# A change to a kernel

A Trainium2 kernel in Tile. Each change is traced through the code before it is run; then its result is given, and at the end why.

## The inputs

From the reference program:

~~~python
kernel_name = 'mk_xattn_seq_d4_seqx_r4_e0be34'
~~~

The reference program's inputs, by name, type and shape:

~~~text
x: float32 [16, 100, 256]
ctx_1024: float32 [16, 361, 256]
L0_xattn_sa_q_W: float32 [256, 256]
L0_xattn_sa_q_b: float32 [256]
L0_xattn_sa_k_W: float32 [256, 256]
L0_xattn_sa_k_b: float32 [256]
L0_xattn_sa_v_W: float32 [256, 256]
L0_xattn_sa_v_b: float32 [256]
L0_xattn_ca_q_W: float32 [256, 256]
L0_xattn_ca_q_b: float32 [256]
L0_xattn_ca_k_W: float32 [256, 256]
L0_xattn_ca_k_b: float32 [256]
L0_xattn_ca_v_W: float32 [256, 256]
L0_xattn_ca_v_b: float32 [256]
L0_xattn_m_Wq: float32 [16, 16, 256]
L0_xattn_m_bq: float32 [16, 16]
L0_xattn_m_Wk: float32 [16, 16, 256]
L0_xattn_m_bk: float32 [16, 16]
L0_xattn_m_Wv: float32 [16, 16, 256]
L0_xattn_m_bv: float32 [16, 16]
L0_xattn_m_Wo: float32 [256, 256]
L0_xattn_m_bo: float32 [256]
L0_xattn_c_Wq: float32 [16, 16, 256]
L0_xattn_c_bq: float32 [16, 16]
L0_xattn_c_Wk: float32 [16, 16, 256]
L0_xattn_c_bk: float32 [16, 16]
L0_xattn_c_Wv: float32 [16, 16, 256]
L0_xattn_c_bv: float32 [16, 16]
L0_xattn_c_Wo: float32 [256, 256]
L0_xattn_c_bo: float32 [256]
L0_xattn_ff_W1: float32 [1024, 256]
L0_xattn_ff_b1: float32 [1024]
L0_xattn_ff_W2: float32 [256, 1024]
L0_xattn_ff_b2: float32 [256]
L0_xattn_ln1_g: float32 [256]
L0_xattn_ln1_b: float32 [256]
L0_xattn_ln2_g: float32 [256]
L0_xattn_ln2_b: float32 [256]
L0_xattn_ln3_g: float32 [256]
L0_xattn_ln3_b: float32 [256]
L1_xattn_sa_wq: float32 [256, 256]
L1_xattn_sa_wk: float32 [256, 256]
L1_xattn_sa_wv: float32 [256, 256]
L1_xattn_sa_wo: float32 [256, 256]
L1_xattn_samlp_wg: float32 [256, 1024]
L1_xattn_samlp_wu: float32 [256, 1024]
L1_xattn_samlp_wd: float32 [1024, 256]
L1_xattn_ca_wq: float32 [256, 256]
L1_xattn_ca_wk: float32 [256, 256]
L1_xattn_ca_wv: float32 [256, 256]
L1_xattn_ca_wo: float32 [256, 256]
L1_xattn_camlp_wg: float32 [256, 1024]
L1_xattn_camlp_wu: float32 [256, 1024]
L1_xattn_camlp_wd: float32 [1024, 256]
L2_xattn_norm1_scale: float32 [256]
L2_xattn_norm2_scale: float32 [256]
L2_xattn_Wq: float32 [256, 256]
L2_xattn_bq: float32 [256]
L2_xattn_Wk: float32 [256, 256]
L2_xattn_bk: float32 [256]
L2_xattn_Wv: float32 [256, 256]
L2_xattn_bv: float32 [256]
L2_xattn_Wz: float32 [256, 256]
L2_xattn_bz: float32 [256]
L2_xattn_Wgz: float32 [256, 256]
L2_xattn_bgz: float32 [256]
L2_xattn_Wgh: float32 [256, 256]
L2_xattn_bgh: float32 [256]
L2_xattn_Wg1: float32 [256, 64]
L2_xattn_bg1: float32 [64]
L2_xattn_Wg2: float32 [64, 256]
L2_xattn_bg2: float32 [256]
L2_xattn_Wgc1: float32 [256, 64]
L2_xattn_bgc1: float32 [64]
L2_xattn_Wgc2: float32 [64, 256]
L2_xattn_bgc2: float32 [256]
L2_xattn_Awq: float32 [256, 256]
L2_xattn_abq: float32 [256]
L2_xattn_Awk: float32 [256, 256]
L2_xattn_abk: float32 [256]
L2_xattn_Awv: float32 [256, 256]
L2_xattn_abv: float32 [256]
L2_xattn_Awo: float32 [256, 256]
L2_xattn_abo: float32 [256]
L2_xattn_Wf1: float32 [256, 1024]
L2_xattn_bf1: float32 [1024]
L2_xattn_Wf2: float32 [1024, 256]
L2_xattn_bf2: float32 [256]
L3_xattn_trans_W: float32 [512, 256]
L3_xattn_trans_b: float32 [256]
~~~

## The kernel

This version passes the check below. Parts that the changes do not touch are left out, as marked.

~~~python
import math
from contextlib import ExitStack, contextmanager
import concourse.bass as bass
import concourse.tile as tile
from concourse import mybir
from concourse.masks import make_identity
from concourse._compat import with_exitstack
F32 = mybir.dt.float32
F32R = mybir.dt.float32r
BF16 = mybir.dt.bfloat16
AF = mybir.ActivationFunctionType
ALU = mybir.AluOpType
AX = mybir.AxisListType
PSUM = bass.MemoryType.PSUM
DRAM = bass.MemoryType.DRAM
P = 128
NB, S, T, D = 16, 100, 361, 256
TC, NTC = 121, 3
TP = TC * NTC
TE = T + 1
TX = 364
FF = 1024
NG, GB = 4, 4
GT = GB * S
# ... lines 25 to 39 left out
def tile_chain(ctx: ExitStack, tc: tile.TileContext, a: dict, out: bass.AP):
    nc = tc.nc
    ctx.enter_context(tc.manual_schedule(engines={mybir.EngineType.PE}))
    const = ctx.enter_context(tc.tile_pool(name="const", bufs=1))
    small = ctx.enter_context(tc.tile_pool(name="small", bufs=4))
# ... lines 45 to 47 left out
    tmp = ctx.enter_context(tc.tile_pool(name="tmp", bufs=3))
    att = ctx.enter_context(tc.tile_pool(name="att", bufs=2))
    with tc.tile_pool(name="warm", bufs=1, space=PSUM) as wps, tc.tile_pool(name="warm_s", bufs=1) as wsb:
# ... lines 51 to 53 left out
        for _ in range(8):
# ... lines 55 to 57 left out
    def vcol(name, c, rows=P):
        k = VCOL[name] + c
        return vec[:rows, k : k + 1]
    def vspan(name, n, rows=P):
# ... lines 62 to 65 left out
    for g in range(NG):
        xs.append(const.tile([P, 2, GT], F32, name=f"x{g}"))
    def load_x(g):
        nc.sync.dma_start(xs[g], xT[:, :, g * GT : (g + 1) * GT])
    ident = const.tile([P, P], F32, name="ident")
# ... lines 71 to 84 left out
    sel4 = tmp.tile([P, 4], F32, tag="t1", name="sel4")
# ... lines 86 to 100 left out
    pexp = [const.tile([S, 4 * S], F32, name=f"P{i}") for i in range(6)]
# ... lines 102 to 108 left out
    def turn(key, of):
        turns[key] = turns.get(key, -1) + 1
        return of[turns[key] % len(of)]
    def wide(v):
        return bass.AP(tensor=v.tensor, offset=v.offset, ap=[list(v.ap[0]), [64, 8], [48, 2], [1, 16]])
    made = [0]
    class Flow:
# ... lines 116 to 119 left out
        def front(self, key, gen):
            self.q.insert(0, (key, gen))
        def step(self, k=0):
# ... lines 123 to 132 left out
        def fill(self, n=1):
            for _ in range(n):
                k = 0
                while k < len(self.q):
                    if not self.free(k):
                        k += 1
                        continue
                    before = made[0]
                    r = self.step(k)
                    if made[0] != before:
                        break
                    if r and r != "end":
                        k += 1
        def need(self, key):
            while key not in self.got:
                k = next(k for k, (o, _) in enumerate(self.q) if o == key)
                if not self.free(k):
                    k = next(i for i, (o, _) in enumerate(self.q) if o[0] != "kv" and o[1] == key[1])
                self.step(k)
            return self.got.pop(key)
# ... lines 153 to 155 left out
    flow = Flow()
# ... lines 157 to 165 left out
    def look_up(out_, in_, func, among=("ln", "gelu", "gelut", "silu"), **kw):
        if table["set"] not in (among if func == AF.Exp else SETS) or func not in SETS[table["set"]][1]:
            table["set"] = next(n for n in among if func in SETS[n][1])
            load = nc.scalar.preload_act_table_set(SETS[table["set"]][0]).ins
            for i in table["used"][-16:]:
                tc.add_manual_dep(load, i.name, NOSYNC, reason="table")
            table["load"], table["used"] = load, []
        with tc.issue_after(table["load"]):
            table["used"].append(nc.scalar.activation(out_, in_, func, **kw).ins)
    NPT = 6
    def clear_pads():
        for t in pexp:
            nc.gpsimd.memset(t[:, T:TP], 0.0)
    REST = "rest"
    def mm(dst, ps):
        made[0] += 1
        n = len(ps)
        for i, (l, r) in enumerate(ps):
            nc.tensor.matmul(dst, lhsT=l, rhs=r, start=i == 0, stop=i == n - 1)
    def mm3(dst, ps, first=True, last=True):
# ... lines 186 to 190 left out
        for i, (l, r) in enumerate(ms):
# ... lines 192 to 194 left out
    def split(hi, lo, src, fast=False):
        nc.vector.tensor_copy(hi, src)
        if fast:
            nc.vector.tensor_tensor(lo, src, hi, ALU.subtract)
        else:
            nc.gpsimd.tensor_tensor(lo, src, hi, ALU.subtract)
    def split_ps(hi, lo, src, bias=None, scale=None):
        if bias is not None:
            nc.scalar.activation(hi, src, AF.Identity, bias=bias)
            nc.vector.scalar_tensor_tensor(lo, src, bias, hi, ALU.add, ALU.subtract)
        else:
# ... lines 206 to 211 stand in the diff
        t = pair()
        for c in range(2):
            split(t[:, 0, c, :], t[:, 1, c, :], x[:, c, :], fast or c == 0)
        return t
    def gcols(t):
        return lambda k: part(t, k, slice(None))
    flip = [0]
    def unit_tile(wp):
        return wp.tile([P, 2, 2, D], F32R, tag="w", name="w")
    def stage_tile(n):
        return stage.tile([P, 2, TX], F32, tag="raw", name="raw")[:, :, :n]
    def load_raw(view):
        raw = stage_tile(D)
        nc.sync.dma_start(raw, view.rearrange("(c p) n -> p c n", p=P))
        return raw
    def unit(wp, view, scale=None, t=None):
        raw = load_raw(view)
        t = unit_tile(wp) if t is None else t
        flip[0] ^= 1
        s = 1.0 if scale is None else scale
        if flip[0]:
            nc.scalar.activation(t[:, 0], raw, AF.Copy, scale=s)
        elif scale is None:
            nc.vector.tensor_copy(t[:, 0], raw)
        else:
            nc.vector.tensor_scalar(t[:, 0], raw, s, None, ALU.mult)
        if scale is None:
            nc.gpsimd.tensor_tensor(t[:, 1], raw, t[:, 0], ALU.subtract)
        else:
            nc.vector.scalar_tensor_tensor(t[:, 1], raw, s, t[:, 0], ALU.mult, ALU.subtract)
# ... lines 242 to 244 left out
    def units_down(wp, name, scale=None):
# ... lines 246 to 248 left out
    def fuse(ps, t, left, right, n=D, at=0, scale=None):
        for ci in range(2):
            b = ps.tile([P, 512], F32, tag="mm", name="fuse_ps")
            mm(b[:, :n], [(left[:, k, ci * P : (ci + 1) * P], right[:, k, :n]) for k in range(2)])
            split_ps(t[:, 0, ci, at : at + n], t[:, 1, ci, at : at + n], b[:, :n], scale=scale)
    def fuse_bias(ps, dst, w, v, add, chunks, rows=P, at=0):
        b = ps.tile([P, 512], F32, tag="mm", name="fuseb_ps")
# ... lines 256 to 258 left out
    def linear(ps, w, x, to, tag="mm"):
# ... lines 260 to 280 left out
        for _ in gen:
# ... lines 282 to 288 left out
        v = ps.tile([P, 512], F32, tag="mm", name="var_ps")
        mm(v[:, :GT], [(ones, sq[:, 0, :])])
        r = tmp.tile([P, GT], F32, tag="t1", name="rstd")
        look_up(r, v[:, :GT], AF.Ln, bias=eps)
        look_up(r, r, AF.Exp, scale=-0.5)
        yield
        return r, sq
    def layernorm(ps, x, gname, bname):
        xa = tmp.tile([P, GT], F32, tag="t1", name="xa")
        nc.vector.tensor_tensor(xa, x[:, 0, :], x[:, 1, :], ALU.add)
        yield REST
        m = ps.tile([P, 512], F32, tag="mm", name="mean_ps")
        mm(m[:, :GT], [(ones, xa)])
        xc = tmp.tile([P, 2, GT], F32, tag="t3", name="xc")
        for c in range(2):
            nc.vector.tensor_tensor(xc[:, c, :], x[:, c, :], m[:, :GT], ALU.subtract)
        yield
        rstd, _ = yield from rstd_of(ps, xc, eps5)
        for c in range(2):
            nc.vector.scalar_tensor_tensor(xc[:, c, :], xc[:, c, :], vcol(gname, c), rstd, ALU.mult, ALU.mult)
            nc.gpsimd.tensor_scalar(x[:, c, :], xc[:, c, :], vcol(bname, c), None, ALU.add)
            yield
    def rmsnorm(ps, x, sname):
        rstd, n = yield from rstd_of(ps, x, eps6)
        t = pair()
        for c in range(2):
            nc.vector.scalar_tensor_tensor(n[:, c, :], x[:, c, :], vcol(sname, c), rstd, ALU.mult, ALU.mult)
            split(t[:, 0, c, :], t[:, 1, c, :], n[:, c, :], fast=c == 0)
        yield
        return t
    def to_dram(src, n, tag):
        dr = dram.tile([2, D, n], F32, tag=tag, name=tag)
        nc.sync.dma_start(
            dr.rearrange("l (c p) t -> p (l c) t", p=P), src[:, :, :, :n].rearrange("p a b t -> p (a b) t").bitcast(F32)
        )
        return dr
# ... lines 325 to 331 stand in the diff
    def project_two(ps, w, x, bias):
        t = twos[0].tile([P, 2, 2, 2, GT], F32R, tag="two", name="two")
        def to(c, b):
            f = tmp.tile([P, GT], F32, tag="t1", name="f2")
            nc.scalar.activation(f, b, AF.Identity, bias=bias(c))
# ... lines 337 to 343 stand in the diff
        e = D // nh
        rs = small.tile([S, nh, 1], F32, tag="rs", name="rs")
        nc.vector.reciprocal(rs[:, :, 0], sums[:, :nh])
        rx = att.tile([S, nh, e], F32, tag="rx", name="rx")
        (nc.vector if nh == 8 else nc.gpsimd).tensor_copy(rx, rs.to_broadcast([S, nh, e]))
        rf = rx.rearrange("p h e -> p (h e)")
        for _ in range(rests):
            yield REST
        tp = ps.tile([P, 512], F32, tag="mm", name="rT_ps")
        made[0] += 1
        for c in range(2):
            nc.tensor.transpose(tp[:, c * S : (c + 1) * S], rf[:, c * P : (c + 1) * P], ident[:S, :S])
# ... lines 356 to 368 stand in the diff
        return [list(range(4 * u, 4 * u + 4)) for u in range(nh // 4)]
    def place(h, nh):
        if nh == 16:
            c, i, j = h // 8, h % 2, (h % 8) // 2
            return c, slice(32 * j, 32 * j + 32), slice(32 * h, 32 * h + 32), i == 0, i == 1
# ... lines 374 to 380 stand in the diff
            return
# ... lines 382 to 411 stand in the diff
                if bl == 0:
                    q[g] = flow.need(("q", g))
                    q[g, "o"] = pair(name="oP")
                    if g + 1 < NG:
                        flow.put(("q", g + 1), pro(g + 1))
                    elif after is not None:
                        after()
                kv[b] = flow.need(("kv", b))
# ... lines 420 to 470 stand in the diff
        for b in range(NB):
            raw = stage_tile(TX)
# ... lines 473 to 479 stand in the diff
        cx = att.tile([P, 2, 2, TX], F32R, tag="cx", name="cx")
        nc.sync.dma_start(
            cx.bitcast(F32), cparts[b].rearrange("l (c p) t -> p l c t", p=P)
        )
        return cx
    def context_kv(ps, b, wk, wv, kbias, nh, free):
        cx = load_context(b)
        yield REST
        t = pair("kc", att, "kc")
# ... lines 489 to 495 stand in the diff
        va = turn("va", vals) if nh == 16 else turn("va4", vals4)
        for c in range(NTC):
            q = ps.tile([P, 512], F32, tag="mm", name="v_ps")
# ... lines 499 to 505 stand in the diff
                yield
        return t, va
    PRODUCTS = ((0, 0), (0, 1), (1, 0))
    def score(e):
        def run(q, bl, k, hs, scs):
            sl = slice(bl * S, (bl + 1) * S)
            by_chunk = {}
            for h, sc in zip(hs, scs):
                by_chunk.setdefault(h * e // P, []).append((h, sc))
            for c, some in by_chunk.items():
                for n, (lq, lk) in enumerate(PRODUCTS):
                    for h, sc in some:
                        at = h * e % P
                        if e == 16:
                            r = slice(at // 32 * 32, at // 32 * 32 + 32)
                            lhs = q[r, lq, c, h % 2, sl]
                        else:
                            r = slice(at, at + e)
                            lhs = q[r, lq, c, sl]
                        nc.tensor.matmul(sc[:S, :TE], lhsT=lhs, rhs=k[r, lk, c, :TE], start=n == 0, stop=n == 2)
        return run
    def self_phase(ps, nh, pro, w, score, epi, mask=None, beside=None, after=None, started=False):
        banks = [[2 * j, 2 * j + 1, 2 * j + 8, 2 * j + 9] for j in range(4)] if nh == 16 else [[0, 2], [1, 3]]
        ng = len(banks) // 2
        m = len(banks[0])
        seq = [(b, u) for b in range(NB) for u in range(ng)]
        N = len(seq)
        q, outs, va, piece, pts = {}, {}, {}, {}, {}
        def soft(n):
            b, u = seq[n]
            g, bl = b // GB, b % GB
            if u == 0:
                if bl == 0:
                    q[g] = flow.need(("q", g))
                    q[g, "o"] = pair(name="oP")
                    if g + 1 < NG:
                        flow.front(("q", g + 1), pro(g + 1))
                    elif after is not None:
                        after()
            scs = [ps.tile([P, 512], F32, tag="sc", name="sc") for _ in range(2)]
            if mask is not None:
                for sc in scs:
                    nc.tensor.matmul(
                        sc[:S, : m * S], lhsT=identr, rhs=mask.rearrange("p a s -> p (a s)"), start=True, stop=False
                    )
            score(q[g], bl, u, scs)
            for j, sc in enumerate(scs):
                hs = banks[2 * u + j]
                s3 = sc[:S, : m * S].rearrange("p (a s) -> p a s", a=m)
                nm = small.tile([S, 4], F32, tag="nm", name="nm", bufs=6)
                nc.vector.tensor_reduce(nm[:, :m], s3, AX.X, ALU.max, negate=True)
                pts[n, j] = pt = turn("P", pexp)
                if turn("whole", (0, 0, 1)):
                    nc.vector.tensor_tensor(
                        pt[:, : m * S].rearrange("p (a s) -> p a s", a=m), s3,
                        nm[:, :m].unsqueeze(2).to_broadcast([S, m, S]), ALU.add,
                    )
                    look_up(pt[:, : m * S], pt[:, : m * S], AF.Exp)
                else:
                    for i in range(m):
                        look_up(
                            pt[:, i * S : (i + 1) * S], sc[:S, i * S : (i + 1) * S], AF.Exp, bias=nm[:, i : i + 1]
                        )
        def turned(n, j):
            b, u = seq[n]
            pt = pts.pop((n, j))
            tp = ps.tile([P, 512], F32, tag="tp", name="pT_ps")
# ... lines 573 to 579 stand in the diff
            g, bl = b // GB, b % GB
            o = ps.tile([P, 512], F32, tag="o", name="o_ps")
            units = head_units(nh)
            half = len(units) // 2 or 1
            for us in (units[:half], units[half:]):
                for hs in us:
                    values(o, hs, nh, va[b], S, lambda k, i: piece[b, hs[i]], 1)
                for hs in us:
                    for h in hs:
                        c, r, cols, new, end = place(h, nh)
                        nc.tensor.matmul(
                            o[r, (2 + c) * S : (3 + c) * S], lhsT=cnt16[h % 2] if nh == 16 else cnt64,
# ... lines 592 to 607 stand in the diff
            else:
# ... lines 609 to 629 stand in the diff
        nj = FF // D
        flow.front(("x", 0), pro(0))
        acc = {}
        def down(g, j, hp):
            if j == 0:
                acc[g] = [ps.tile([P, 512], F32, tag="tp", name="down_ps") for _ in range(2)]
            for c in range(2):
                mm3(
                    acc[g][c][:, :GT], [(wcols(w2[j], kk, c), part(hp, kk, slice(None))) for kk in range(2)],
                    first=j == 0, last=j == nj - 1,
                )
            if j == nj - 1:
                x = xs[g]
                for c, b in enumerate(acc.pop(g)):
                    if b2 is None:
                        nc.vector.tensor_tensor(x[:, c, :], b[:, :GT], x[:, c, :], ALU.add)
                    else:
                        nc.vector.scalar_tensor_tensor(
                            x[:, c, :], b[:, :GT], vcol(b2, c), x[:, c, :], ALU.add, ALU.add
                        )
                if done is not None:
                    done(g)
        before = None
        for g in range(NG):
            X = flow.need(("x", g))
            if g + 1 < NG:
                flow.put(("x", g + 1), pro(g + 1))
            for j in range(nj):
                hp = pair(name="hp")
                for kk in range(2):
                    h = tmp.tile([P, GT], F32, tag="t1", name="hid")
# ... lines 661 to 672 left out
            b = ps.tile([P, 512], F32, tag="sc", name="up_ps")
# ... lines 674 to 680 left out
                b = ps.tile([P, 512], F32, tag="sc", name="up_ps")
# ... lines 682 to 686 left out
    class Ps:
        wide = True
        two = False
        def __init__(self):
            self.p = {
                t: ctx.enter_context(tc.tile_pool(name=f"ps_{t}", bufs=n, space=PSUM))
                for t, n in (("sc", 4), ("sx", 1), ("tp", 1), ("mm", 1), ("o", 1))
            }
        def tile(self, shape, dt, tag, name):
            if tag == "tp" and self.wide:
                tag = turn("tp", ("tp", "sx"))
            if tag == "mm" and self.two:
                tag = turn("mm", ("mm", "o"))
            return self.p[tag].tile(shape, dt, tag=tag, name=name)
    ps = Ps()
    st_lw = ExitStack()
    with ExitStack() as st:
# ... lines 704 to 706 left out
        twos.append(st_first.enter_context(tc.tile_pool(name="twos", bufs=2)))
# ... lines 708 to 710 left out
        def attention0(pre, m, at, w, bs, raws):
            for i, x in enumerate("qkv"):
                raw, nxt = next(raws), next(raws)
# ... lines 714 to 722 left out
            raw = next(raws)
# ... lines 724 to 746 left out
        def pro_s0(g):
            X = split_x(xs[g])
# ... lines 749 to 751 left out
        def score0(q, bl, u, scs):
            _, q, k = q
            sl = slice(bl * S, (bl + 1) * S)
# ... lines 755 to 767 left out
        def pro_c0(g):
            X = split_x(xs[g])
            yield REST
            return (yield from project_two(ps, wc["q"], gcols(X), bc["q"]))
        def epi_c0(g, oP):
            yield REST
            yield from out_residual(ps, wc["o"], oP, xs[g], bc["o"])
            yield from layernorm(ps, xs[g], "ln2_g", "ln2_b")
        def beside():
# ... lines 777 to 781 left out
            for _ in range(8):
# ... lines 783 to 786 left out
        ps.two = True
        for n in (0, 0, 2, 1):
            next(first)
            next(first)
            flow.fill(n)
        flow.fill()
        ps.two = False
        opened = []
        def kv_c0(b, free):
            return context_kv(ps, b, wc["k"], wc["v"], bc["k"], 16, free)
        def first_c0():
            flow.put(("q", 0), pro_c0(0))
# ... lines 799 to 808 stand in the diff
        w2 = units_down(wx, "L0_ff_W2T")
        wu = units_up(wp, "L1_samlp_wu")
        def attention1(pre):
            return [unit(lw, a[f"L1_{pre}_w{x}"], 0.125 if x == "q" else None) for x in "qkvo"]
        def pro_s1(g):
            yield from layernorm(ps, xs[g], "ln3_g", "ln3_b")
            X = split_x(xs[g])
            yield REST
            q = yield from project(ps, wq, gcols(X), pool=(lq, "lq"))
            k = yield from project(ps, wk, gcols(X))
            return X, q, k
        def epi1(w):
            def epi(g, oP):
                yield REST
                yield from out_residual(ps, w, oP, xs[g], None)
            return epi
        wq, wk, wv, wo = attention1("sa")
        ff_phase(
            ps, split_gen, gelu_up(ps, AF.Gelu, w1, "ff_b1"), w2, "ff_b2",
            after=lambda: flow.put(("q", 0), pro_s1(0)),
        )
        def score1(Xqk, bl, u, scs):
            _, q, k = Xqk
            sl = slice(bl * S, (bl + 1) * S)
            for c in range(2):
                for n, (lq, lk) in enumerate(PRODUCTS):
                    for j, sc in enumerate(scs):
                        r = slice(64 * j, 64 * j + 64)
                        nc.tensor.matmul(
# ... lines 838 to 846 stand in the diff
            yield REST
            return (yield from project(ps, wq1, gcols(X), pool=(lq, "lq")))
        def kv_c1(b, free):
            return context_kv(ps, b, wk1, wv1, None, 4, free)
        def first_c1():
            flow.put(("q", 0), pro_c1(0))
            flow.put(("kv", 0), kv_c1(0, lambda: True))
        ff_phase(ps, split_gen, swiglu_up(ps, wg, wu), wd, None, after=first_c1)
# ... lines 855 to 861 stand in the diff
        half2 = sw[:, 9:13]
        made2 = {}
        def prepare2():
            wz, wzz, wqh, wv1 = (unit_tile(lw) for _ in range(4))
            small_w = pair("lq", lq, "small_w").rearrange("p l k t -> p (l k t)")
            wg1 = small_w[:, : 4 * P].rearrange("p (l k n) -> p l k n", l=2, k=2)
            wg2 = small_w[:, 4 * P : 8 * P].rearrange("p (l n) -> p l n", l=2)
            made2.update(wz=wz, wzz=wzz, wqh=wqh, wv1=wv1, wg1=wg1, wg2=wg2)
            for i, (wn, w1n, bn, b1n) in enumerate((("WzT", "Wg1", "bz", "bg1"), ("WkT", "Wgc1", "bk", "bgc1"))):
                raw = load_raw(a[f"L2_{wn}"])
# ... lines 872 to 876 left out
                fuse(ps, wg1, raw, nxt, 64, 64 * i)
                fuse_bias(ps, bg1, nxt, lambda k: vcol(bn, k), vspan(b1n, 1)[64 * i : 64 * i + 64], 1, 64, 64 * i)
                yield
                if i == 0:
                    fuse(ps, wzz, raw, wgz)
                    fuse_bias(ps, bgz, wgz, lambda k: vcol("bz", k), vspan("bgz", 2), 2)
                    nc.vector.tensor_tensor(bgz, bgz, vspan("bgh", 2), ALU.add)
                    yield
            unit(None, a["L2_Wz"], 0.5, wz)
            nc.vector.tensor_scalar(bz, vspan("bz", 2), 0.5, None, ALU.mult)
            g2raw = stage_tile(D)[:, 0, :]
            nc.sync.dma_start(g2raw[:64], a["L2_Wg2"])
            nc.sync.dma_start(g2raw[64:], a["L2_Wgc2"])
            split(wg2[:, 0, :], wg2[:, 1, :], g2raw)
            nc.vector.tensor_scalar(half2[:, 0:2], vspan("bg2", 2), 0.5, None, ALU.mult)
            nc.vector.tensor_scalar(half2[:, 2:4], vspan("bgc2", 2), 0.5, None, ALU.mult)
            yield REST
            raw, nxt = load_raw(a["L2_WqT"]), load_raw(a["L2_Awq"])
# ... lines 895 to 912 left out
    with ExitStack() as st2:
        l2 = st2.enter_context(tc.tile_pool(name="l2", bufs=1, reuse_waits="tile"))
        zt = l2.tile([P, 2, NB, S], F32, name="zt")
        gt = l2.tile([P, 2, NB, S], F32, name="gt")
        ht = l2.tile([P, 2, NB, S], F32, name="ht")
# ... lines 918 to 923 left out
        def prep(g):
            xg = gcols(Xs[g])
            b = ps.tile([P, 512], F32, tag="mm", name="g1_ps")
            mm3(b[:, :GT], [(part(wg1, k, slice(None)), xg(k)) for k in range(2)])
            h = tmp.tile([P, GT], F32, tag="t1", name="gh")
# ... lines 929 to 936 left out
            yield from linear(
                ps, wzz, xg,
                lambda c, b: nc.vector.tensor_scalar(grp(ht, c, g), b, bgz[:, c : c + 1], None, ALU.add), "sc",
            )
            for c in range(2):
                cs = slice(c * P, (c + 1) * P)
                bs = [ps.tile([P, 512], F32, tag="sc", name="g2_ps") for _ in range(2)]
                for n, (lw_, lh) in enumerate(PRODUCTS):
                    for i in range(2):
                        r = slice(64 * i, 64 * i + 64)
                        nc.tensor.matmul(
                            bs[i][:, :GT], lhsT=wg2[r, lw_, cs], rhs=hp[r, lh, :], start=n == 0, stop=n == 2
# ... lines 949 to 951 left out
                for i in range(2):
                    t = tmp.tile([P, GT], F32, tag="t1", name="th")
                    look_up(t, bs[i][:, :GT], AF.Tanh, bias=half2[:, 2 * i + c : 2 * i + c + 1], scale=0.5)
                    ts.append(t)
                nc.vector.tensor_scalar(ts[1], ts[1], 1.0, 0.25, ALU.add, ALU.mult)
                nc.vector.scalar_tensor_tensor(ts[0], ts[0], 1.0, ts[1], ALU.add, ALU.mult)
                nc.vector.tensor_scalar(ts[0], ts[0], 1e-6, 1.0 - 1e-6, ALU.max, ALU.min)
                nc.vector.tensor_scalar(grp(gt, c, g), ts[0], 0.5, None, ALU.add)
                yield
        while any(o[0] == "n" for o, _ in flow.q):
            flow.fill()
        Xs += [flow.need(("n", g)) for g in range(NG)]
        for g in range(NG):
            flow.put(("p", g), prep(g))
        flow.drain()
        for g in range(NG):
# ... lines 968 to 994 stand in the diff
                nc.gpsimd.tensor_tensor(ht[:, :, :, t], th, db, ALU.add)
                yield
        steps = scan()
        def step():
            with tc.high_priority():
                next(steps, None)
        with ExitStack() as st:
            wp = st.enter_context(tc.tile_pool(name="wb", bufs=3, reuse_waits="tile"))
            step()
            awk, awv, awo = (unit(wp, a[f"L2_Aw{x}"]) for x in "kvo")
            def pro_c2(g):
# ... lines 1006 to 1008 left out
                )
            def kv_c2(b, free):
                return context_kv(ps, b, awk, awv, lambda c: vcol("abk", c), 8, free)
            flow.put(("q", 0), pro_c2(0))
            flow.put(("kv", 0), kv_c2(0, lambda: True))
            for n in range(9):
                flow.fill()
                if n % 2:
                    step()
            def epi2(g, oP):
# ... lines 1019 to 1025 stand in the diff
        ps.wide, ps.two = True, True
        wp = st2.enter_context(tc.tile_pool(name="wc", bufs=10, reuse_waits="tile"))
        ctp = st2.enter_context(tc.tile_pool(name="ctp", bufs=2, reuse_waits="tile"))
        w1, w2 = units_up(wp, "L2_Wf1"), units_down(wp, "L2_Wf2")
        for _ in steps:
            pass
        for g in range(NG):
            for c in range(2):
                nc.vector.tensor_tensor(xs[g][:, c, :], xs[g][:, c, :], grp(ht, c, g), ALU.add)
        ff_phase(
            ps, lambda g: rmsnorm(ps, xs[g], "norm2_scale"), gelu_up(ps, AF.Gelu_apprx_tanh, w1, "bf1"), w2, "bf2"
        )
        wt = [unit(wp, a["L3_W"][i * D : (i + 1) * D, :]) for i in range(2)]
        outT = out.rearrange("(c p) t -> p c t", p=P)
        X3, ti3, sc3, pt3, pT3 = {}, {}, {}, {}, {}
        def soft3(b):
            g, bl = b // GB, b % GB
            if b == 0:
                X3[0] = split_x(xs[0])
            if bl == 0:
                ti3[g] = pair(name="ti")
            cx = load_context(b)
            sl = slice(bl * S, (bl + 1) * S)
            sc = ps.tile([P, 512], F32, tag="sc", name="sc")
            mm3(sc[:S, :TE], [(part(X3[g], k, sl), part(cx, k, slice(0, TE))) for k in range(2)])
            nm = small.tile([S, 4], F32, tag="nm", name="nm", bufs=6)
            nc.vector.tensor_reduce(nm[:, 0:1], sc[:S, :T], AX.X, ALU.max, negate=True)
            pt = pt3[b] = turn("P", pexp)
            look_up(pt[:, :T], sc[:S, :T], AF.Exp, ("exp",), bias=nm[:, 0:1], accum_out=nm[:, 1:2])
            nc.vector.reciprocal(nm[:, 2:3], nm[:, 1:2])
            nc.vector.tensor_scalar(pt[:, :T], pt[:, :T], nm[:, 2:3], None, ALU.mult)
        def turned3(b):
            pt = pt3.pop(b)
            tp = ps.tile([P, 512], F32, tag="tp", name="pT_ps")
            for c in range(NTC):
                nc.tensor.transpose(tp[:TC, c * S : (c + 1) * S], pt[:, c * TC : (c + 1) * TC], ident[:S, :S])
            pT = pT3[b] = att.tile([P, 4 * S], F32, tag="pT", name="pT", bufs=NPT)
            evac(pT[:TC, : NTC * S], tp[:TC, : NTC * S], True)
        def weigh3(b):
            g, bl = b // GB, b % GB
            sl = slice(bl * S, (bl + 1) * S)
            ct = ctp.tile([TC, NTC, D], F32, tag="ct", name="ct")
            nc.sync.dma_start(ct, a["ctxp"][b].rearrange("(c p) d -> p c d", p=TC))
            pT = pT3.pop(b)
# ... lines 1070 to 1079 left out
        def last(g):
            X, ti = X3.pop(g), ti3.pop(g)
# ... lines 1082 to 1084 left out
                b = ps.tile([P, 512], F32, tag="mm", name="y_ps")
# ... lines 1086 to 1094 left out
        ps.two = False
# ... lines 1096 to 1164 left out
~~~

## The check

Each version is built for the chip and then run in the instruction-level simulator with its race detector on. The run must end, and the outputs must be finite and agree with the reference within bounds. A version can fail by a data race, a semaphore race, a deadlock, NaN or inf, wrong values, a read of memory that it has not written, or a refusal by the build. The simulator fills memory that was never written with NaN and refuses most reads of bytes that still belong to an earlier tile. Tile gives a tile its slot at its first write; tiles of one tag take their slots in the order in which the code first writes them, while other ready work may be reordered; a deadlock over slots is found when the kernel is built. The race detector takes semaphore waits and drains, with what follows from them, as order. Queue order serves between TensorE's matmuls and transposes, except in the row-tile case below; on another engine it does not order a compute instruction's write after an earlier compute instruction's read, whatever the distance. It also counts as data races, when nothing orders them, two engines on one PSUM bank and 32-partition quadrant, reads included; two matmuls from different row tiles of one tiling mode into one bank and quadrant; and two Pool instructions in which different Q7 cores both read or both write the same 16 partitions, the cores being counted from each operand's start partition. A wait on an engine's compute instruction covers its earlier compute instructions. Most reads of SBUF or PSUM bytes last written under another tensor's name are refused, padding included.

## Change 1, to the kernel above

~~~diff
--- before.py
+++ after.py
@@ -206,6 +206,14 @@
             s = 1.0 if scale is None else scale
             nc.scalar.activation(hi, src, AF.Copy, scale=s)
             nc.vector.scalar_tensor_tensor(lo, src, s, hi, ALU.mult, ALU.subtract)
+    def split_by(hi, lo, src, bias=None, scale=None):
+        f = tmp.tile([P, GT], F32, tag="t1", name="f1")[:, : src.shape[-1]]
+        if bias is not None:
+            nc.scalar.activation(f, src, AF.Identity, bias=bias)
+        else:
+            nc.scalar.activation(f, src, AF.Copy, scale=1.0 if scale is None else scale)
+        nc.gpsimd.tensor_copy(hi, f)
+        nc.gpsimd.tensor_tensor(lo, f, hi, ALU.subtract)
     def pair(tag="xp", pool=None, name="xp"):
         return (pool or pairs).tile([P, 2, 2, GT], F32R, tag=tag, name=name)
     def split_x(x, fast=True):
@@ -325,7 +333,7 @@
     def project(ps, w, x, bias=None, pool=None):
         t = pair(pool[1], pool[0], "lq") if pool else pair("kc", att, "kc")
         yield from linear(
-            ps, w, x, lambda c, b: split_ps(t[:, 0, c, :], t[:, 1, c, :], b, None if bias is None else bias(c))
+            ps, w, x, lambda c, b: split_by(t[:, 0, c, :], t[:, 1, c, :], b, None if bias is None else bias(c))
         )
         return t
     twos = []
@@ -337,7 +345,11 @@
             for i in range(2):
                 m = parity[:, i : i + 1]
                 nc.vector.tensor_scalar(t[:, 0, c, i, :], f, m, None, ALU.mult)
-                nc.vector.scalar_tensor_tensor(t[:, 1, c, i, :], f, m, t[:, 0, c, i, :], ALU.mult, ALU.subtract)
+                if i == 0:
+                    nc.vector.scalar_tensor_tensor(t[:, 1, c, i, :], f, m, t[:, 0, c, i, :], ALU.mult, ALU.subtract)
+                else:
+                    nc.gpsimd.tensor_scalar(f, f, m, None, ALU.mult)
+                    nc.gpsimd.tensor_tensor(t[:, 1, c, i, :], f, t[:, 0, c, i, :], ALU.subtract)
         yield from linear(ps, w, x, to)
         return t
     def recips(ps, sums, nh, rests):
@@ -356,13 +368,10 @@
         rT = att.tile([P, 2 * S], F32, tag="rT", name="rT")
         nc.scalar.copy(rT, tp[:, : 2 * S])
         return rT
-    def normalise(o, rT, oP, bl):
-        of = att.tile([P, 2, S], F32, tag="of", name="of")
-        nc.vector.tensor_tensor(
-            of, o[:, : 2 * S].rearrange("p (c s) -> p c s", c=2), rT.rearrange("p (c s) -> p c s", c=2), ALU.mult
-        )
+    def split_o(of, oP, bl):
         sl = slice(bl * S, (bl + 1) * S)
-        split(oP[:, 0, :, sl], oP[:, 1, :, sl], of)
+        nc.gpsimd.tensor_copy(oP[:, 0, :, sl], of)
+        nc.gpsimd.tensor_tensor(oP[:, 1, :, sl], of, oP[:, 0, :, sl], ALU.subtract)
     def head_units(nh):
         if nh == 16:
             return [[8 * c + i + 2 * j for j in range(4)] for c in range(2) for i in range(2)]
@@ -374,7 +383,7 @@
         e = D // nh
         c, j = h * e // P, (h * e) % P
         return c, slice(j, j + e), slice(h * e, (h + 1) * e), True, True
-    def values(o, hs, nh, va, rows, pT, n):
+    def values(o, hs, nh, va, rows, pT, n, alone=False):
         if nh == 4 and len(hs) == 4:
             for u in range(2):
                 values(o, hs[2 * u : 2 * u + 2], nh, va, rows, lambda k, i: pT(k, 2 * u + i), n)
@@ -382,30 +391,30 @@
         for k in range(n):
             for i, h in enumerate(hs):
                 c, r, cols, new, end = place(h, nh)
+                at = 0 if alone else c * S
                 nc.tensor.matmul(
-                    o[r, c * S : (c + 1) * S], lhsT=va[:rows, k, cols], rhs=pT(k, i),
-                    start=new and k == 0, stop=end and k == n - 1,
+                    o[r, at : at + S], lhsT=va[:rows, k, cols], rhs=pT(k, i),
+                    start=(new or alone) and k == 0, stop=(end or alone) and k == n - 1,
                 )
     def evac(dst, src, act):
         if act:
             nc.scalar.copy(dst, src)
         else:
             nc.vector.tensor_copy(dst, src)
-    def cross_phase(ps, nh, pro, load_kv, score, epi, act_of, after=None, started=False, beat=None, fills=(1, 1), **sets):
+    def cross_phase(ps, nh, pro, load_kv, score, epi, plan, after=None, started=False, beat=None, strict=False, **sets):
         clear_pads()
         units = head_units(nh)
         nu = nh // 4
         seq = [(b, u) for b in range(NB) for u in range(nu)]
         N = len(seq)
-        kv, q, outs, pts, pTs, total = {}, {}, {}, {}, {}, {}
+        kv, q, of, pts, pTs, total, scs, nms = {}, {}, {}, {}, {}, {}, {}, {}
         done = [-1]
-        beat = beat or (lambda: None)
         def kv_of(b):
             flow.front(("kv", b), load_kv(b, lambda: nh != 16 or done[0] >= b - 2))
         if not started:
             flow.put(("q", 0), pro(0))
             kv_of(0)
-        def soft(n):
+        def scores(n):
             b, u = seq[n]
             g, bl = b // GB, b % GB
             if u == 0:
@@ -420,51 +429,87 @@
                 if b + 1 < NB:
                     kv_of(b + 1)
                 total[b] = small.tile([S, 16], F32, tag="sums", name="sums")
-            scs = [ps.tile([P, 512], F32, tag="sc", name="sc") for _ in range(4)]
-            score(q[g], bl, kv[b][0], units[u], scs)
-            for i, (h, sc) in enumerate(zip(units[u], scs)):
-                nm = small.tile([S, 1], F32, tag="nm1", name="nm1", bufs=6)
-                nc.vector.tensor_reduce(nm, sc[:S, :T], AX.X, ALU.max, negate=True)
-                pts[n, i] = pt = turn("P", pexp)
-                look_up(pt[:, :T], sc[:S, :T], AF.Exp, **sets, bias=nm, accum_out=total[b][:, h : h + 1])
-            if u == nu - 1:
-                flow.front(("r", f"b{b}"), recips(ps, total.pop(b), nh, sum(fills)))
-        def turned(n, two):
+            scs[n] = [ps.tile([P, 512], F32, tag="sc", name="sc") for _ in range(4)]
+            score(q[g], bl, kv[b][0], units[u], scs[n])
+        def high(n, i):
+            nms[n, i] = nm = small.tile([S, 1], F32, tag="nm1", name="nm1", bufs=6)
+            nc.vector.tensor_reduce(nm, scs[n][i][:S, :T], AX.X, ALU.max, negate=True)
+        def soft(n, i):
+            b, u = seq[n]
+            h = units[u][i]
+            pts[n, i] = pt = turn("P", pexp)
+            look_up(
+                pt[:, :T], scs[n][i][:S, :T], AF.Exp, **sets, bias=nms.pop((n, i)), accum_out=total[b][:, h : h + 1]
+            )
+            if i == 3:
+                scs.pop(n)
+                if u == nu - 1:
+                    flow.front(("r", f"b{b}"), recips(ps, total.pop(b), nh, plan.count("m")))
+        def turned(n, two, acts):
+            tps = []
             for i in two:
                 pt = pts.pop((n, i))
                 tp = ps.tile([P, 512], F32, tag="tp", name="pT_ps")
                 for c in range(NTC):
                     nc.tensor.transpose(tp[:TC, c * S : (c + 1) * S], pt[:, c * TC : (c + 1) * TC], ident[:S, :S])
+                tps.append(tp)
+            for i, tp, act in zip(two, tps, acts):
                 pTs[n, i] = pT = att.tile([P, 4 * S], F32, tag="pT", name="pT", bufs=NPT)
-                evac(pT[:TC, : NTC * S], tp[:TC, : NTC * S], turn("ev", act_of))
+                evac(pT[:TC, : NTC * S], tp[:TC, : NTC * S], act)
         def weigh(n):
             b, u = seq[n]
+            g, bl = b // GB, b % GB
             if u == 0:
-                outs[b] = ps.tile([P, 512], F32, tag="o", name="o_ps")
-            values(
-                outs[b], units[u], nh, kv[b][1], TC, lambda k, i: pTs[n, i][:TC, k * S : (k + 1) * S], NTC
-            )
+                of[b] = att.tile([P, 2, S], F32, tag="of", name="of")
+            o = ps.tile([P, 512], F32, tag="o", name="o_ps")
+            values(o, units[u], nh, kv[b][1], TC, lambda k, i: pTs[n, i][:TC, k * S : (k + 1) * S], NTC, nh > 4)
+            if nh == 4:
+                nc.vector.tensor_copy(of[b], o[:, : 2 * S].rearrange("p (c s) -> p c s", c=2))
+            elif nh == 16 and u % 2:
+                nc.vector.tensor_tensor(of[b][:, u // 2], o[:, :S], of[b][:, u // 2], ALU.add)
+            else:
+                nc.vector.tensor_copy(of[b][:, u * 4 // nh if nh == 16 else u], o[:, :S])
+            for i in range(4):
+                pTs.pop((n, i))
             if u == nu - 1:
-                g, bl = b // GB, b % GB
-                normalise(outs.pop(b), flow.need(("r", f"b{b}")), q[g, "o"], bl)
+                rT = flow.need(("r", f"b{b}"))
+                f = of.pop(b)
+                nc.gpsimd.tensor_tensor(f, f, rT.rearrange("p (c s) -> p c s", c=2), ALU.mult)
+                split_o(f, q[g, "o"], bl)
                 kv.pop(b)
                 done[0] = b
                 if bl == GB - 1:
                     flow.put(("e", g), epi(g, q[g, "o"]))
-        for n in range(N + 2):
-            if n < N:
-                soft(n)
-            if n >= 2:
-                weigh(n - 2)
-            if 1 <= n <= N:
-                turned(n - 1, (2, 3))
-            beat()
-            flow.fill(fills[0])
-            beat()
-            flow.fill(fills[1])
-            if n < N:
-                turned(n, (0, 1))
-            beat()
+        guard = ExitStack()
+        if strict:
+            guard.enter_context(
+                tc.manual_schedule(engines={mybir.EngineType.DVE, mybir.EngineType.Activation})
+            )
+        with guard:
+            for n in range(N + 2):
+                if n < N:
+                    scores(n)
+                    high(n, 0)
+                    high(n, 1)
+                    soft(n, 0)
+                if n >= 2:
+                    weigh(n - 2)
+                if n < N:
+                    high(n, 2)
+                    soft(n, 1)
+                for k, what in enumerate(plan):
+                    if what == "b" and 1 <= n <= N:
+                        turned(n - 1, (2, 3), (0, nh != 16))
+                    if k == 0 and n < N:
+                        high(n, 3)
+                        soft(n, 2)
+                        soft(n, 3)
+                    if what == "a" and n < N:
+                        turned(n, (0, 1), (0, 1))
+                    if what == "m":
+                        flow.fill()
+                    if what == "s":
+                        beat()
     cparts = []
     def split_context():
         view = a["ctxT"].rearrange("(c p) t -> p c t", p=P)
@@ -473,7 +518,7 @@
             nc.sync.dma_start(raw, view[:, :, b * TX : (b + 1) * TX])
             yield
             cx = att.tile([P, 2, 2, TX], F32R, tag="cx", name="cx")
-            nc.vector.tensor_copy(cx[:, 0], raw)
+            nc.gpsimd.tensor_copy(cx[:, 0], raw)
             nc.gpsimd.tensor_tensor(cx[:, 1], raw, cx[:, 0], ALU.subtract)
             cparts.append(to_dram(cx, TX, f"cx{b}"))
     def load_context(b):
@@ -489,7 +534,7 @@
         for c in range(2):
             q = ps.tile([P, 512], F32, tag="mm", name="k_ps")
             mm3(q[:, :TE], [(wcols(wk, k, c), part(cx, k, slice(0, TE))) for k in range(2)])
-            split_ps(t[:, 0, c, :TE], t[:, 1, c, :TE], q[:, :TE], None if kbias is None else kbias(c))
+            split_by(t[:, 0, c, :TE], t[:, 1, c, :TE], q[:, :TE], None if kbias is None else kbias(c))
             yield
         while not free():
             yield REST
@@ -499,7 +544,7 @@
             sl = slice(c * TC, (c + 1) * TC)
             mm3(q[:TC, :D], [(part(cx, k, sl), part(wv, k, slice(0, D))) for k in range(2)])
             if nh == 16:
-                evac(wide(va[:, c, :]), q[:TC, :D].rearrange("p (a i e) -> p a i e", i=2, e=16), c != 0)
+                evac(wide(va[:, c, :]), q[:TC, :D].rearrange("p (a i e) -> p a i e", i=2, e=16), False)
             else:
                 evac(va[:, c, :D], q[:TC, :D], c != 0)
             if c + 1 < NTC:
@@ -573,7 +618,7 @@
             for i in range(m):
                 nc.tensor.transpose(tp[:S, i * S : (i + 1) * S], pt[:, i * S : (i + 1) * S], ident[:S, :S])
             pT = att.tile([P, 4 * S], F32, tag="pT", name="pT", bufs=NPT)
-            evac(pT[:S, : m * S], tp[:S, : m * S], turn("ev", (0, 1)))
+            evac(pT[:S, : m * S], tp[:S, : m * S], True)
             for i, h in enumerate(banks[2 * u + j]):
                 piece[b, h] = pT[:S, i * S : (i + 1) * S]
         def weigh(b):
@@ -592,16 +637,18 @@
                             rhs=piece.pop((b, h)), start=new, stop=end,
                         )
             va.pop(b)
-            r = att.tile([P, 2 * S], F32, tag="rT", name="rT")
-            nc.vector.reciprocal(r, o[:, 2 * S : 4 * S])
-            normalise(o, r, q[g, "o"], bl)
+            r = att.tile([P, 2, S], F32, tag="rT", name="rT")
+            nc.vector.reciprocal(r, o[:, 2 * S : 4 * S].rearrange("p (c s) -> p c s", c=2))
+            of = att.tile([P, 2, S], F32, tag="of", name="of")
+            nc.vector.tensor_tensor(of, o[:, : 2 * S].rearrange("p (c s) -> p c s", c=2), r, ALU.mult)
+            split_o(of, q[g, "o"], bl)
             if bl == GB - 1:
                 flow.put(("e", g), epi(g, q[g, "o"]))
         def self_v(b):
             X, bl = q[b // GB][0], b % GB
             sl = slice(bl * S, (bl + 1) * S)
             v = va[b] = turn("va", vals)
-            p = ps.tile([P, 512], F32, tag="mm", name="v_ps")
+            p = ps.tile([P, 512], F32, tag="sc", name="v_ps")
             mm3(p[:S, :D], [(part(X, k, sl), part(w["v"], k, slice(0, D))) for k in range(2)])
             if nh == 16:
                 evac(wide(v[:S, 0, :]), p[:S, :D].rearrange("p (a i e) -> p a i e", i=2, e=16), True)
@@ -609,21 +656,21 @@
                 evac(v[:S, 0, :D], p[:S, :D], True)
         if not started:
             flow.put(("q", 0), pro(0))
-        for n in range(N + 2):
+        for n in range(N + 1):
             if n < N:
                 soft(n)
-            if 1 <= n <= N:
-                turned(n - 1, 0)
-            flow.fill()
-            if 1 <= n <= N:
-                turned(n - 1, 1)
-            if n >= 2 and seq[n - 2][1] == ng - 1:
-                weigh(seq[n - 2][0])
+            if n >= 1 and seq[n - 1][1] == ng - 1:
+                weigh(seq[n - 1][0])
             if n < N and seq[n][1] == ng - 1:
                 self_v(seq[n][0])
             if beside is not None and n % 2 == 0:
                 next(beside, None)
             flow.fill()
+            if ng == 1 or n % 2 == 0:
+                flow.fill()
+            if n < N:
+                turned(n, 0)
+                turned(n, 1)
     def hidden_split(hp, kk, h):
         split(hp[:, 0, kk, :], hp[:, 1, kk, :], h, fast=kk == 0)
     def ff_phase(ps, pro, up, w2, b2, after=None, done=None):
@@ -799,10 +846,10 @@
             flow.put(("kv", 0), kv_c0(0, lambda: opened))
         self_phase(ps, 16, pro_s0, w, score0, epi_s0, mask, beside=beside(), after=first_c0, started=True)
         opened.append(True)
+        ps.two = True
         w1 = units_up(wp, "L0_ff_W1T")
-        cross_phase(ps, 16, pro_c0, kv_c0, score(16), epi_c0, (0, 1), started=True)
+        cross_phase(ps, 16, pro_c0, kv_c0, score(16), epi_c0, "bmam", started=True, strict=True)
         st_first.close()
-        ps.two = True
         wx = st.enter_context(tc.tile_pool(name="wx", bufs=4, reuse_waits="tile"))
         lw = st_lw.enter_context(tc.tile_pool(name="lw", bufs=4, side="right", reuse_waits="tile"))
         lq = st_lw.enter_context(tc.tile_pool(name="lq", bufs=2, side="right", reuse_waits="tile"))
@@ -838,9 +885,11 @@
                             sc[:S, c * S : (c + 1) * S], lhsT=q[r, lq, c, sl], rhs=k[r, lk, c, sl],
                             start=n == 0, stop=n == 2,
                         )
+        ps.two = False
         wg = units_up(wp, "L1_samlp_wg")
         wd = units_down(wx, "L1_samlp_wd")
         self_phase(ps, 4, pro_s1, {"v": wv}, score1, epi1(wo), started=True)
+        ps.two = True
         wq1, wk1, wv1, wo1 = attention1("ca")
         def pro_c1(g):
             X = split_x(xs[g])
@@ -855,7 +904,7 @@
         wg1, wu1 = units_up(wp, "L1_camlp_wg"), units_up(wp, "L1_camlp_wu")
         wd1 = units_down(wx, "L1_camlp_wd")
         cross_phase(
-            ps, 4, pro_c1, kv_c1, score(64), epi1(wo1), (0, 1), started=True, fills=(3, 4)
+            ps, 4, pro_c1, kv_c1, score(64), epi1(wo1), "bmmmammmm", started=True
         )
         sw = const.tile([P, 16], F32, name="sw")
         bqh, bg1, bo2, bgz, bz = sw[:, 0:2], sw[:, 2:3], sw[:, 3:5], sw[:, 5:7], sw[:, 7:9]
@@ -968,27 +1017,30 @@
             flow.got.pop(("p", g))
         ps.wide, ps.two = False, False
         wgh = load_raw(a["L2_Wgh"])
+        WIDE = 6
         def scan():
             th = small.tile([P, 2, NB], F32, tag="th", name="th", bufs=2)
             look_up(th, ht[:, :, :, 0], AF.Tanh, ("exp",), scale=0.5)
             nc.vector.scalar_tensor_tensor(ht[:, :, :, 0], th, 1.0, zt[:, :, :, 0], ALU.add, ALU.mult)
             yield
             for t in range(1, S):
+                n = min(t, WIDE)
                 b = ps.tile([P, 512], F32, tag="sx", name="h_ps")
-                u = b[:, : 2 * NB].rearrange("p (c b) -> p c b", c=2)
-                nc.tensor.matmul(u, lhsT=ident, rhs=ht[:, :, :, t], start=True, stop=False)
+                v = b[:, : 2 * NB * n].rearrange("p (c b t) -> p c b t", c=2, t=n)
                 h = ht[:, :, :, t - 1]
                 for c in range(2):
                     for k in range(2):
                         nc.tensor.matmul(
-                            u[:, c], lhsT=wgh[:, k, c * P : (c + 1) * P], rhs=ht[:, k, :, t - 1],
-                            start=False, stop=c == 1 and k == 1,
+                            v[:, c], lhsT=wgh[:, k, c * P : (c + 1) * P], rhs=ht[:, k, :, t - n : t],
+                            start=k == 0, stop=k == 1,
                         )
                 da = small.tile([P, 2, NB], F32, tag="da", name="da", bufs=2)
                 nc.vector.scalar_tensor_tensor(da, h, -0.5, zt[:, :, :, t], ALU.mult, ALU.add)
                 db = small.tile([P, 2, NB], F32, tag="db", name="db", bufs=2)
                 nc.gpsimd.tensor_tensor(db, h, gt[:, :, :, t], ALU.mult)
                 nc.gpsimd.tensor_tensor(db, db, zt[:, :, :, t], ALU.add)
+                u = small.tile([P, 2, NB], F32, tag="u", name="u", bufs=2)
+                nc.vector.tensor_tensor(u, v[:, :, :, n - 1], ht[:, :, :, t], ALU.add)
                 th = small.tile([P, 2, NB], F32, tag="th", name="th", bufs=2)
                 look_up(th, u, AF.Tanh, ("exp",), scale=0.5)
                 nc.gpsimd.tensor_tensor(th, th, da, ALU.mult)
@@ -1019,7 +1071,7 @@
                 yield REST
                 yield from out_residual(ps, awo, oP, xs[g], None)
             cross_phase(
-                ps, 8, pro_c2, kv_c2, score(32), epi2, (1, 0), started=True, beat=step, fills=(2, 2), among=("exp",)
+                ps, 8, pro_c2, kv_c2, score(32), epi2, "bsmmasmms", started=True, beat=step, among=("exp",)
             )
             flow.drain()
         st_lw.close()
~~~

### Trace

1. The hunks in order.
- `split_by` added: `tmp` tag "t1", ACT out of PSUM, then two Pool operations.
- `project` now calls `split_by`.
- `project_two`: for i == 1 the low part moves to Pool and scales `f` in place.
- `normalise` becomes `split_o`, on Pool.
- `values` gains `alone`: output at column 0, with a start and stop per unit.
- `cross_phase` is rewritten: `scores`, `high`, `soft`, `turned`, `weigh`, a plan string and strict order. An `of` tile from `att` collects the output, and each unit gets its own "o" tile.
- `split_context`: high part on Pool. `context_kv`: `split_by`, and `evac` on DVE for 16 heads.
- `self_phase`: loop of N + 1, `evac` on ACT, `v_ps` from tag "sc", `r` and `of` in 3-D shape.
- `ps.two` is toggled at other places; the plans are "bmam", "bmmmammmm" and "bsmmasmms".
- `scan`: up to 6 time columns per matmul, and a new small tag "u".

2. `split_by`: is the slice wide enough, and does Pool touch PSUM? `f` has GT = 4 × 100 = 400 columns; the `context_kv` source is `q[:, :TE]`, 362. PSUM is read only by `nc.scalar.activation`; Pool reads `f` and `hi`, both SBUF. The PSUM page of the Trainium skill bars Pool from PSUM, and nothing here crosses that. In `split_context`, `raw` is SBUF.

3. `project_two`: does Pool overwrite `f` before DVE has used it? The in-place `nc.gpsimd.tensor_scalar(f, f, m, ...)` is traced after both DVE products for i = 0 and the high product for i = 1. All three read `f`, and Tile tracks that write-after-read across engines with semaphores. The low part is then f·m − hi, as before.

4. `self_phase`, nh = 16: `ng = 2`, m = 4, N = 32.
- n = 0: `soft(0)`, then `turned(0, 0)` and `turned(0, 1)`.
- n = 1: `soft(1)`, `self_v(0)`, `turned(1, ...)`; four "pT" tiles are now live out of 6.
- n = 2: `soft(2)`, then `weigh(0)` consumes all four, then `turned(2, ...)` takes two.
- n = 32: only `weigh(15)`.

`va[0]` is set at n = 1, before its use at n = 2. `v_ps` is a third "sc" tile against 4 slots, and `evac` reads it at once. For nh = 4, `ng = 1`: `self_v(b)` at n = b comes before `weigh(b)` at n = b + 1. `of` is written whole, [P, 2, S], by one `tensor_tensor` per batch.

5. Slots in `cross_phase` with "bmam". At trip n, before `weigh(n - 2)`, the "pT" tiles held are 4 of n − 2 and 2 of n − 1, so 6 of 6; the weigh frees 4 before 'b' adds 2. `pexp` holds 2 left from n − 1 plus 4 from n, 6 of 6. "sc" needs 4, and all are read by the `soft` calls before `scores(n + 1)`. `turned` takes two "tp" tiles before either `evac`; with `wide` true they sit in "tp" and "sx". For nh = 8, `wide` is false and both use the single "tp" bank: the second's transposes wait on the first's `evac`, which depends on the first's transposes and on a "pT" slot that the earlier `weigh(n - 2)` frees, and runs on an engine not held to code order there. No cycle shows. The bodies of `linear`, `out_residual` and parts of `Flow` are left out, so this covers the printed lines.

6. `values` with `alone`, nh = 16. `head_units(16)` gives u = 0: c 0, i 0; u = 1: c 0, i 1; u = 2: c 1, i 0; u = 3: c 1, i 1. Each unit's four heads fill rows 0–127 in four 32-row strips at columns 0–99 of a fresh "o" tile, with start at k == 0. `wide` puts even heads' values in the low 16 columns of their 32 and odd heads' in the high 16, so units 0 + 1 must be summed into `of[:, 0]` and units 2 + 3 into `of[:, 1]`. Does `weigh` do that?

7. The lines are `elif nh == 16 and u % 2:` with `of[b][:, u // 2]` as both input and output, and otherwise `nc.vector.tensor_copy(of[b][:, u * 4 // nh if nh == 16 else u], o[:, :S])`. By hand, with nh = 16:
- u = 0: index 0·4 // 16 = 0. Copy to `of[:, 0]`.
- u = 1: add into index 1 // 2 = 0.
- u = 2: index 2·4 // 16 = 8 // 16 = 0. Copy to `of[:, 0]`, over the finished sum.
- u = 3: add with input and output index 3 // 2 = 1. It reads `of[:, 1]`.

8. Has anything written `of[:, 1]` in this tile? The tile comes from `att.tile([P, 2, S], F32, tag="of", name="of")` at u == 0, new for each batch. Its writes up to u = 3 are the three above, all to half 0. There is no memset, and the `split_o` and `rT` multiply come later. The bytes at columns 100–199 were last written in `self_phase`, under an earlier tile of the same tag from the same `att` pool, so they are not fresh NaN but another tile's data. The simulator refuses such a read. It happens for b = 0 on any schedule, because the copies never name index 1.

9. The other head counts. nh = 8: units u = 0, 1 copy to index u, and `place` gives c = u; sound. nh = 4: one unit, both halves copied from `o[:, : 2 * S]`.

10. `scan`: 2·16·6 = 192 fp32 columns in one bank. c = 1's start clears the bank's bits after c = 0's group is complete, so the data stays. The history `t - n : t` is already final for each t, and n = 1 at t = 1. `u` adds the column n − 1 product to `ht[:, :, :, t]`, replacing the identity matmul. One PSUM input, one SBUF input: legal on DVE.

11. Weighing. No build refusal or slot cycle follows from the printed lines, though strict DVE and ACT order around unseen generators leaves a small chance of a deadlock at build. The index `u * 4 // nh` is certain: in the first 16-head cross phase, the fourth unit of batch 0 adds onto a half of `of` that this tile never wrote. Wrong values would follow from the overwritten half 0, but the refused read comes first. The forecast is a read of bytes still belonging to an earlier tile.

Verdict before the run: it reads memory that it has not written, or goes out of bounds (chance of passing: 3 in 100).

### Result

The version read memory that it had not written, or went out of bounds.

~~~text
RuntimeError: Attempt to read data for sbuf tensor of_3096 (id: 323) accessed memory that's potentially conflicting with
  - of_2751 (line 642, id: 279)
~~~

## Trying a fix

Steps 7 and 8 found this fault: `of_3096` is the cross-phase tile whose unwritten half 1 is read at u = 3, and `of_2751`, line 642, is the earlier `self_phase` tile. The copy index must be u // 2, matching the add.

~~~diff
--- before.py
+++ after.py
@@ -469,5 +469,5 @@
                 nc.vector.tensor_tensor(of[b][:, u // 2], o[:, :S], of[b][:, u // 2], ALU.add)
             else:
-                nc.vector.tensor_copy(of[b][:, u * 4 // nh if nh == 16 else u], o[:, :S])
+                nc.vector.tensor_copy(of[b][:, u // 2 if nh == 16 else u], o[:, :S])
             for i in range(4):
                 pTs.pop((n, i))
~~~

With 16 heads the copies at u = 0 and u = 2 now write halves 0 and 1, and the adds at u = 1 and u = 3 complete the same halves. Eight heads keep index u. No tile or instruction is added, so slots are unchanged. The build already reached a simulated read, which weighs against a slot deadlock; a later race or wrong value in the rewritten phases could still have been hidden. Chance of passing: 88 in 100.

The patched version passed the check.

The run confirms that the index was the whole of what failed the check; the patched version was not run on a chip. The patch cures the fault: with 16 heads each half of `of` now gets its copy and then its add. It adds no order and gives up no part of the change. `split_by`, the plan strings and `scan` passed only together, so no hunk is proven alone.

## Why change 1 failed

The stated check decides the case: most reads of bytes last written under another tensor's name are refused, this one included, whatever values they hold. The likely instruction is the `tensor_tensor` of u = 3 in batch 0; the message names none.

Before the change, `values` accumulated all units in one "o" bank, `place` giving start and stop, and `normalise` wrote the whole `of` tile with one `tensor_tensor`, so no half was read before it was written.

A chip has no such check (not run). By the code, half 0 would lose the sum of units 0 and 1, and half 1 would be unit 3 plus stale data, so the attention output would be wrong.

The trace in hindsight. The trace's forecast was right. Steps 7 and 8 decided it, and the run of the patched version bears them out.

Step 5 is false in one count: "`pexp` holds 2 left from n − 1 plus 4 from n, 6 of 6". The 'b' of k == 0 runs `turned(n - 1, (2, 3), ...)` before `soft(n, 2)` and `soft(n, 3)`, so at most 4 are pending.

Step 5 rested on left-out bodies, as it said. The first result already settled the doubt about a deadlock at build, because the simulator ran a program. The patched version keeps the other changes, so `split_by`, the Pool splits and `scan` pass the check together.

To carry over. When partial results that one PSUM bank used to accumulate are summed into an SBUF tile instead, work out the index of every first copy and every in-place add for each head count, and check that each added-to half was written first in that tile, by a copy or otherwise, and that no later copy overwrites a sum.
